# Gathering a third late group on the sync queue by byte offset, with the weight loads moved to the scalar queue

A Trainium2 kernel in raw Bass, reviewed for correctness before it was run.

## The reference

~~~python
import numpy as np
import jax
import jax.numpy as jnp
def _softmax(x, axis=-1):
    return jax.nn.softmax(x, axis=axis)
def _gelu(x):
    return jax.nn.gelu(x, approximate=True)
def _silu(x):
    return jax.nn.silu(x)
def _sigmoid(x):
    return jax.nn.sigmoid(x)
def _layernorm(x, axis=-1, eps=1e-05):
    m = jnp.mean(x, axis=axis, keepdims=True)
    v = jnp.var(x, axis=axis, keepdims=True)
    return (x - m) / jnp.sqrt(v + eps)
def _scatter_add(tgt, idx, src, axis=0):
    return tgt.at[idx].add(src)
def _segment_sum(src, seg, n):
    return jax.ops.segment_sum(src, seg, n)
kernel_name = 'mk_dlrm_tower_d1_rec_r8_2fca9b'
def setup_inputs(seed: int=0):
    np.random.seed(seed)
    _w = jnp.asarray
    def _rec_inputs():
        import jax
        import jax.numpy as jnp
        _tk = jax.random.key(seed)
        dense_ctx = jax.random.normal(jax.random.fold_in(_tk, 190), (512, 16), jnp.float32)
        ids = jnp.stack([jax.random.randint(jax.random.fold_in(_tk, 200 + f), (512,), 0, v, jnp.int32) for f, v in enumerate([12500, 1000, 1000, 1250, 12500, 12500, 12500, 1000, 12500, 1000, 1250, 1250, 1000, 1250, 1000, 1000, 12500, 1250, 12500, 1250, 12500, 1250, 1250, 1000, 1000, 1250, 1250, 1250, 1250, 1250, 1000, 1000])], axis=1)
        tbl_0 = 0.05 * jax.random.normal(jax.random.fold_in(_tk, 500 + 0), (12500, 256), jnp.float32)
        tbl_1 = 0.05 * jax.random.normal(jax.random.fold_in(_tk, 500 + 1), (1000, 256), jnp.float32)
        tbl_2 = 0.05 * jax.random.normal(jax.random.fold_in(_tk, 500 + 2), (1000, 256), jnp.float32)
        tbl_3 = 0.05 * jax.random.normal(jax.random.fold_in(_tk, 500 + 3), (1250, 256), jnp.float32)
        tbl_4 = 0.05 * jax.random.normal(jax.random.fold_in(_tk, 500 + 4), (12500, 256), jnp.float32)
        tbl_5 = 0.05 * jax.random.normal(jax.random.fold_in(_tk, 500 + 5), (12500, 256), jnp.float32)
        tbl_6 = 0.05 * jax.random.normal(jax.random.fold_in(_tk, 500 + 6), (12500, 256), jnp.float32)
        tbl_7 = 0.05 * jax.random.normal(jax.random.fold_in(_tk, 500 + 7), (1000, 256), jnp.float32)
        tbl_8 = 0.05 * jax.random.normal(jax.random.fold_in(_tk, 500 + 8), (12500, 256), jnp.float32)
        tbl_9 = 0.05 * jax.random.normal(jax.random.fold_in(_tk, 500 + 9), (1000, 256), jnp.float32)
        tbl_10 = 0.05 * jax.random.normal(jax.random.fold_in(_tk, 500 + 10), (1250, 256), jnp.float32)
        tbl_11 = 0.05 * jax.random.normal(jax.random.fold_in(_tk, 500 + 11), (1250, 256), jnp.float32)
        tbl_12 = 0.05 * jax.random.normal(jax.random.fold_in(_tk, 500 + 12), (1000, 256), jnp.float32)
        tbl_13 = 0.05 * jax.random.normal(jax.random.fold_in(_tk, 500 + 13), (1250, 256), jnp.float32)
        tbl_14 = 0.05 * jax.random.normal(jax.random.fold_in(_tk, 500 + 14), (1000, 256), jnp.float32)
        tbl_15 = 0.05 * jax.random.normal(jax.random.fold_in(_tk, 500 + 15), (1000, 256), jnp.float32)
        tbl_16 = 0.05 * jax.random.normal(jax.random.fold_in(_tk, 500 + 16), (12500, 256), jnp.float32)
        tbl_17 = 0.05 * jax.random.normal(jax.random.fold_in(_tk, 500 + 17), (1250, 256), jnp.float32)
        tbl_18 = 0.05 * jax.random.normal(jax.random.fold_in(_tk, 500 + 18), (12500, 256), jnp.float32)
        tbl_19 = 0.05 * jax.random.normal(jax.random.fold_in(_tk, 500 + 19), (1250, 256), jnp.float32)
        tbl_20 = 0.05 * jax.random.normal(jax.random.fold_in(_tk, 500 + 20), (12500, 256), jnp.float32)
        tbl_21 = 0.05 * jax.random.normal(jax.random.fold_in(_tk, 500 + 21), (1250, 256), jnp.float32)
        tbl_22 = 0.05 * jax.random.normal(jax.random.fold_in(_tk, 500 + 22), (1250, 256), jnp.float32)
        tbl_23 = 0.05 * jax.random.normal(jax.random.fold_in(_tk, 500 + 23), (1000, 256), jnp.float32)
        tbl_24 = 0.05 * jax.random.normal(jax.random.fold_in(_tk, 500 + 24), (1000, 256), jnp.float32)
        tbl_25 = 0.05 * jax.random.normal(jax.random.fold_in(_tk, 500 + 25), (1250, 256), jnp.float32)
        tbl_26 = 0.05 * jax.random.normal(jax.random.fold_in(_tk, 500 + 26), (1250, 256), jnp.float32)
        tbl_27 = 0.05 * jax.random.normal(jax.random.fold_in(_tk, 500 + 27), (1250, 256), jnp.float32)
        tbl_28 = 0.05 * jax.random.normal(jax.random.fold_in(_tk, 500 + 28), (1250, 256), jnp.float32)
        tbl_29 = 0.05 * jax.random.normal(jax.random.fold_in(_tk, 500 + 29), (1250, 256), jnp.float32)
        tbl_30 = 0.05 * jax.random.normal(jax.random.fold_in(_tk, 500 + 30), (1000, 256), jnp.float32)
        tbl_31 = 0.05 * jax.random.normal(jax.random.fold_in(_tk, 500 + 31), (1000, 256), jnp.float32)
        _rk = jax.random.fold_in(_tk, 7)
        W_top1 = 0.0441942 * jax.random.normal(jax.random.fold_in(_tk, 801), (512, 512), jnp.float32)
        W_top2 = 0.0441942 * jax.random.normal(jax.random.fold_in(_tk, 802), (512, 256), jnp.float32)
        W_top3 = 0.0625 * jax.random.normal(jax.random.fold_in(_tk, 803), (256, 1), jnp.float32)
        b_top1 = jnp.zeros((512,), jnp.float32)
        b_top2 = jnp.zeros((256,), jnp.float32)
        return (dense_ctx, ids, tbl_0, tbl_1, tbl_2, tbl_3, tbl_4, tbl_5, tbl_6, tbl_7, tbl_8, tbl_9, tbl_10, tbl_11, tbl_12, tbl_13, tbl_14, tbl_15, tbl_16, tbl_17, tbl_18, tbl_19, tbl_20, tbl_21, tbl_22, tbl_23, tbl_24, tbl_25, tbl_26, tbl_27, tbl_28, tbl_29, tbl_30, tbl_31, W_top1, b_top1, W_top2, b_top2, W_top3)
    dense_ctx, ids, tbl_0, tbl_1, tbl_2, tbl_3, tbl_4, tbl_5, tbl_6, tbl_7, tbl_8, tbl_9, tbl_10, tbl_11, tbl_12, tbl_13, tbl_14, tbl_15, tbl_16, tbl_17, tbl_18, tbl_19, tbl_20, tbl_21, tbl_22, tbl_23, tbl_24, tbl_25, tbl_26, tbl_27, tbl_28, tbl_29, tbl_30, tbl_31, W_top1, b_top1, W_top2, b_top2, W_top3 = _rec_inputs()
    def _L0_rec_setup():
        import jax, jax.numpy as jnp
        import numpy as np
        B, N, D = (1024, 32, 256)
        key = jax.random.key(seed)
        x = jax.random.normal(key, (B, N, D), dtype=jnp.float32)
        return {'x': x}
    _L0_rec_all = _L0_rec_setup()
    _L0_rec_in = {k: v for k, v in _L0_rec_all.items() if k in ()}
    del _L0_rec_all
    return {'dense_ctx': dense_ctx, 'ids': ids, 'tbl_0': tbl_0, 'tbl_1': tbl_1, 'tbl_2': tbl_2, 'tbl_3': tbl_3, 'tbl_4': tbl_4, 'tbl_5': tbl_5, 'tbl_6': tbl_6, 'tbl_7': tbl_7, 'tbl_8': tbl_8, 'tbl_9': tbl_9, 'tbl_10': tbl_10, 'tbl_11': tbl_11, 'tbl_12': tbl_12, 'tbl_13': tbl_13, 'tbl_14': tbl_14, 'tbl_15': tbl_15, 'tbl_16': tbl_16, 'tbl_17': tbl_17, 'tbl_18': tbl_18, 'tbl_19': tbl_19, 'tbl_20': tbl_20, 'tbl_21': tbl_21, 'tbl_22': tbl_22, 'tbl_23': tbl_23, 'tbl_24': tbl_24, 'tbl_25': tbl_25, 'tbl_26': tbl_26, 'tbl_27': tbl_27, 'tbl_28': tbl_28, 'tbl_29': tbl_29, 'tbl_30': tbl_30, 'tbl_31': tbl_31, 'W_top1': W_top1, 'b_top1': b_top1, 'W_top2': W_top2, 'b_top2': b_top2, 'W_top3': W_top3}
def reference(dense_ctx, ids, tbl_0, tbl_1, tbl_2, tbl_3, tbl_4, tbl_5, tbl_6, tbl_7, tbl_8, tbl_9, tbl_10, tbl_11, tbl_12, tbl_13, tbl_14, tbl_15, tbl_16, tbl_17, tbl_18, tbl_19, tbl_20, tbl_21, tbl_22, tbl_23, tbl_24, tbl_25, tbl_26, tbl_27, tbl_28, tbl_29, tbl_30, tbl_31, W_top1, b_top1, W_top2, b_top2, W_top3):
    import jax
    import jax.numpy as jnp
    def _L0_rec_ref(x):
        import jax, jax.numpy as jnp
        import numpy as np
        B, N, D = (1024, 32, 256)
        b, n, d = x.shape
        iu, ju = jnp.triu_indices(n, k=1)
        dots = jnp.einsum('bnd,bmd->bnm', x, x)
        return dots[:, iu, ju]
    e = jnp.stack([tbl_0[ids[:, 0]], tbl_1[ids[:, 1]], tbl_2[ids[:, 2]], tbl_3[ids[:, 3]], tbl_4[ids[:, 4]], tbl_5[ids[:, 5]], tbl_6[ids[:, 6]], tbl_7[ids[:, 7]], tbl_8[ids[:, 8]], tbl_9[ids[:, 9]], tbl_10[ids[:, 10]], tbl_11[ids[:, 11]], tbl_12[ids[:, 12]], tbl_13[ids[:, 13]], tbl_14[ids[:, 14]], tbl_15[ids[:, 15]], tbl_16[ids[:, 16]], tbl_17[ids[:, 17]], tbl_18[ids[:, 18]], tbl_19[ids[:, 19]], tbl_20[ids[:, 20]], tbl_21[ids[:, 21]], tbl_22[ids[:, 22]], tbl_23[ids[:, 23]], tbl_24[ids[:, 24]], tbl_25[ids[:, 25]], tbl_26[ids[:, 26]], tbl_27[ids[:, 27]], tbl_28[ids[:, 28]], tbl_29[ids[:, 29]], tbl_30[ids[:, 30]], tbl_31[ids[:, 31]]], axis=1)
    z = _L0_rec_ref(e)
    z = z.reshape(z.shape[0], -1)
    h = jnp.concatenate([z, dense_ctx], axis=1)
    h = jnp.maximum(h @ W_top1 + b_top1, 0.0)
    h = jnp.maximum(h @ W_top2 + b_top2, 0.0)
    y = h @ W_top3
    return y
_drawn_inputs = setup_inputs
def setup_inputs(seed=0):
    import zlib
    import numpy as np
    out = dict(_drawn_inputs(seed))
    spreads = {'b_top1': (0.0, 0.1), 'b_top2': (0.0, 0.1)}
    factors = {}
    for name, (base, spread) in spreads.items():
        noise = np.random.default_rng([zlib.crc32(name.encode()), seed]).standard_normal(out[name].shape)
        drawn = base * np.exp(spread * noise) if base else spread * noise
        out[name] = jnp.asarray(drawn.astype(out[name].dtype))
    for name, factor in factors.items():
        out[name] = (out[name] * factor).astype(out[name].dtype)
    return out
~~~

## The kernel before

This version passed the check below.

~~~python
from contextlib import ExitStack
import concourse.bass as bass
from concourse import mybir
F32 = mybir.dt.float32
I32 = mybir.dt.int32
ALU = mybir.AluOpType
ACT = mybir.ActivationFunctionType
P = 128
FIELDS = 32
QUADS = P // FIELDS
BATCH = 512
DIM = 256
CHUNKS = DIM // P
GROUPS = BATCH // QUADS
STEP = 16
PAIRS = STEP // 2
HALF = STEP // 2
STEPS = GROUPS // STEP
BLOCK_STEPS = 2
BLOCK = BLOCK_STEPS * STEP * QUADS
BLOCKS = BATCH // BLOCK
SLOTS = FIELDS // QUADS
H1 = 512
H2 = 256
N1 = H1 // P
N2 = H2 // P
DENSE = 16
SP_GROUPS = (GROUPS - STEP + 2, GROUPS - STEP + 3)
SP_ROWS = len(SP_GROUPS) * P
SP_LOAD = 32
def tower_kernel(nc, ids, sp_ids, tables, dense, w1, w2, vectors, y):
    with ExitStack() as ctx:
        def sb(name, shape, dt=F32):
            return ctx.enter_context(nc.sbuf_tensor(name, shape, dt))
        def psum(name, shape):
            return ctx.enter_context(nc.psum_tensor(name, shape, F32))
        def sem(name):
            return ctx.enter_context(nc.semaphore(name))
        ids_sb = sb("ids_sb", [P, GROUPS + 1], I32)
        idx = sb("idx", [P, GROUPS], I32)
        ident = sb("ident", [P, P])
        rows = sb("rows", [P, STEP, DIM])
        sp_ids_sb = sb("sp_ids_sb", [1, 2, SP_ROWS], I32)
        sp_idx = sb("sp_idx", [1, SP_ROWS], I32)
        sp_rows = sb("sp_rows", [P, len(SP_GROUPS), DIM])
        xt = sb("xt", [P, 2, 2, DIM])
        z = sb("z", [P, SLOTS, BATCH])
        w1_sb = sb("w1_sb", [P, SLOTS, H1])
        w2_sb = sb("w2_sb", [P, N1, H2])
        vec_sb = sb("vec_sb", [P, N1 + 2 * N2])
        h1 = sb("h1", [P, N1, BLOCK])
        h2 = sb("h2", [P, N2, BLOCK])
        y_row = sb("y_row", [1, BATCH])
        b1 = vec_sb[:, 0:N1]
        b2 = vec_sb[:, N1:N1 + N2]
        w3 = vec_sb[:, N1 + N2:N1 + 2 * N2]
        xt_ps = psum("xt_ps", [P, 2, 2, DIM])
        gram_ps = psum("gram_ps", [P, 2, HALF, P])
        act_ps = psum("act_ps", [P, 4, BLOCK])
        dve_ps = psum("dve_ps", [P, 2, BLOCK])
        h1_ps = [act_ps[:, 0, :], act_ps[:, 1, :], act_ps[:, 2, :], dve_ps[:, 0, :]]
        h2_ps = [act_ps[:, 3, :], dve_ps[:, 1, :]]
        y_ps = act_ps[0:1, 0, :]
        ids_loaded = sem("ids_loaded")
        dense_loaded = sem("dense_loaded")
        w1_loaded = sem("w1_loaded")
        w2_loaded = sem("w2_loaded")
        vec_loaded = sem("vec_loaded")
        idx_ready = sem("idx_ready")
        ident_zeroed = sem("ident_zeroed")
        ident_ready = sem("ident_ready")
        rows_landed = [sem(f"rows_landed_{n}") for n in range(STEP)]
        sp_ids_loaded = sem("sp_ids_loaded")
        sp_idx_ready = sem("sp_idx_ready")
        sp_rows_landed = [sem(f"sp_rows_landed_{n}") for n in range(len(SP_GROUPS))]
        transposed = sem("transposed")
        xt_dve = sem("xt_dve")
        xt_act = sem("xt_act")
        gram_done = sem("gram_done")
        z_dve = sem("z_dve")
        z_act = sem("z_act")
        h1_done = sem("h1_done")
        h1_act = sem("h1_act")
        h1_dve = sem("h1_dve")
        h2_done = sem("h2_done")
        h2_act = sem("h2_act")
        h2_dve = sem("h2_dve")
        y_done = sem("y_done")
        y_free = sem("y_free")
        y_stored = sem("y_stored")
        z_by_quad = z[:].rearrange("p s (g q) -> p q g s", q=QUADS)
        def copy_dots(copy, quads, first, slot0, count):
            half, at = slot0 // HALF, slot0 % HALF
            for q in quads:
                for jq in range(QUADS):
                    lo = 1 if jq == 0 else 0
                    j0 = FIELDS * q + SLOTS * jq
                    last = copy(
                        z_by_quad[FIELDS * jq:FIELDS * (jq + 1), q, bass.ds(first, count), lo:SLOTS],
                        gram_ps[FIELDS * q:FIELDS * (q + 1), half, at:at + count, j0 + lo:j0 + SLOTS])
            return last
        block = ctx.enter_context(nc.Block())
        @block.sync
        def _(sp):
            sp.dma_start(ids_sb[:], ids).then_inc(ids_loaded, 16)
            sp.dma_start(sp_ids_sb[:], sp_ids).then_inc(sp_ids_loaded, 16)
            sp.wait_ge(transposed, 2)
            sp.dma_start(z[0:FIELDS, 0, :], dense).then_inc(dense_loaded, 16)
            for n in range(SLOTS):
                sp.wait_ge(transposed, n + 3)
                sp.dma_start(w1_sb[:, n, :], w1[:, n, :]).then_inc(w1_loaded, 16)
            sp.wait_ge(transposed, SLOTS + 3)
            sp.dma_start(w2_sb[:], w2.rearrange("(k p) n -> p k n", p=P)).then_inc(w2_loaded, 16)
            sp.wait_ge(sp_idx_ready, 1)
            for at in range(0, SP_ROWS, SP_LOAD):
                _, row_ids = nc.values_load_multi_w_load_instructions(
                    sp_idx[:, at:at + SP_LOAD], engines=[mybir.EngineType.SP],
                    min_val=0, max_val=tables.shape[0] - 1,
                    skip_runtime_bounds_check_because="each DMA checks its own address against the table's end")
                for n, row_id in enumerate(row_ids):
                    group, p = divmod(at + n, P)
                    sp.dma_start(sp_rows[p:p + 1, group, :],
                                 tables[bass.ds(row_id, 1), :]
                                 ).then_inc(sp_rows_landed[group], 16)
            sp.wait_ge(y_free, 1 + BLOCKS)
            sp.dma_start(y.rearrange("b o -> o b"), y_row[:]).then_inc(y_stored, 16)
            sp.wait_ge(y_stored, 16)
        @block.gpsimd
        def _(pool):
            nc.gpsimd.memset(ident[:], 0.0).then_inc(ident_zeroed, 1)
            pool.wait_ge(ident_zeroed, 1)
            nc.gpsimd.affine_select(out=ident[:], in_=ident[:], compare_op=ALU.not_equal, fill=1.0,
                                    base=0, pattern=[[-1, P]], channel_multiplier=1).then_inc(ident_ready, 1)
            pool.wait_ge(idx_ready, 1)
            for g in range(GROUPS):
                if g in SP_GROUPS:
                    continue
                if g == STEP:
                    pool.wait_ge(idx_ready, 2)
                if g >= STEP:
                    pool.wait_ge(transposed, g - STEP + 1)
                pool.indirect_dma_start(rows[:, g % STEP, :], None, tables,
                                        bass.IndirectOffsetOnAxis(idx[:, g:g + 1], 0)
                                        ).then_inc(rows_landed[g % STEP], 16)
        @block.tensor
        def _(pe):
            def transpose_group(s, n, bank, place, by_sp=None):
                if by_sp is None:
                    x = rows[:, n, :]
                    pe.wait_ge(rows_landed[n], 16 * (s + 1))
                else:
                    x = sp_rows[:, by_sp, :]
                    pe.wait_ge(sp_rows_landed[by_sp], 16 * P)
                for k in range(CHUNKS):
                    last = nc.tensor.transpose(xt_ps[:, bank, place, P * k:P * (k + 1)],
                                               x[:, P * k:P * (k + 1)], ident[:])
                last.then_inc(transposed, 1)
            def gram_group(n, bank, place):
                for k in range(CHUNKS):
                    x = xt[:, bank, place, P * k:P * (k + 1)]
                    last = nc.tensor.matmul(gram_ps[:, n // HALF, n % HALF, :], x, x,
                                            start=(k == 0), stop=(k == CHUNKS - 1))
                return last
            def transpose_pair(s, p, last=False):
                for place in range(2):
                    g = GROUPS - STEP + 2 * p + place
                    transpose_group(s, 2 * p + place, p % 2, place,
                                    SP_GROUPS.index(g) if last and g in SP_GROUPS else None)
            def gram_pair(s, p):
                if p % (HALF // 2) == 0:
                    pe.wait_ge(z_dve, 2 * s + 2 * p // HALF + 1)
                    pe.wait_ge(z_act, 2 * s + 2 * p // HALF + 1)
                pe.wait_ge(xt_act if p % 2 else xt_dve, PAIRS // 2 * s + p // 2 + 1)
                gram_group(2 * p, p % 2, 0)
                gram_group(2 * p + 1, p % 2, 1).then_inc(gram_done, 1)
            def step(s, mlp=None, last=False):
                for p in range(1, PAIRS - last):
                    transpose_pair(s, p, last)
                    gram_pair(s, p - 1)
                    if mlp and p in mlp:
                        mlp[p]()
                if not last:
                    transpose_pair(s + 1, 0)
                    gram_pair(s, PAIRS - 1)
                    return
                transpose_group(s, STEP - 2, 1, 0)
                gram_pair(s, PAIRS - 2)
                transpose_group(s, STEP - 1, 0, 0)
                pe.wait_ge(xt_act, PAIRS // 2 * (s + 1))
                gram_group(STEP - 2, 1, 0)
                pe.wait_ge(xt_dve, PAIRS // 2 * (s + 1) + 1)
                gram_group(STEP - 1, 0, 0).then_inc(gram_done, 1)
            def h1_part(col, features):
                for m in features:
                    for s in range(SLOTS):
                        last = nc.tensor.matmul(h1_ps[m], w1_sb[:, s, P * m:P * (m + 1)],
                                                z[:, s, bass.ds(col, BLOCK)],
                                                start=(s == 0), stop=(s == SLOTS - 1))
                last.then_inc(h1_done, 1)
            def h2_all(b):
                for m in range(N2):
                    for k in range(N1):
                        if m == 0 and k in (0, N1 - 1):
                            pe.wait_ge(h1_dve if k else h1_act, b + 1)
                        last = nc.tensor.matmul(h2_ps[m], w2_sb[:, k, P * m:P * (m + 1)],
                                                h1[:, k, :], start=(k == 0), stop=(k == N1 - 1))
                    last.then_inc(h2_done, 1)
            def y_all(b):
                for m in range(N2):
                    pe.wait_ge(h2_dve if m else h2_act, b + 1)
                    last = nc.tensor.matmul(y_ps[:, :], w3[:, m:m + 1], h2[:, m, :],
                                            start=(m == 0), stop=(m == N2 - 1))
                last.then_inc(y_done, 1)
            def mlp_stages(b, col, halves):
                def first():
                    pe.wait_ge(z_dve, 2 + halves)
                    pe.wait_ge(z_act, 2 + halves)
                    pe.wait_ge(y_free, b + 1)
                    h1_part(col, range(N1 - 1))
                return {1: first, 2: lambda: h1_part(col, [N1 - 1]),
                        4: lambda: h2_all(b), 5: lambda: y_all(b)}
            pe.wait_ge(ident_ready, 1)
            transpose_pair(0, 0)
            step(0)
            pe.wait_ge(dense_loaded, 16)
            pe.wait_ge(w1_loaded, 16 * SLOTS)
            pe.wait_ge(w2_loaded, 16)
            pe.wait_ge(vec_loaded, 16)
            with pe.Fori(0, BLOCKS - 1) as b:
                step(BLOCK_STEPS * b + 1)
                step(BLOCK_STEPS * b + 2, mlp_stages(b, BLOCK * b, 2 * BLOCK_STEPS * (b + 1)))
            step(STEPS - 1, last=True)
            for _, stage in sorted(mlp_stages(BLOCKS - 1, BATCH - BLOCK, 2 * STEPS).items()):
                stage()
        @block.vector
        def _(dve):
            dve.wait_ge(ids_loaded, 16)
            for lo, hi in ((0, STEP), (STEP, GROUPS)):
                nc.vector.tensor_tensor(idx[:, lo:hi], ids_sb[:, lo:hi],
                                        ids_sb[:, GROUPS:GROUPS + 1].to_broadcast([P, hi - lo]),
                                        ALU.add).then_inc(idx_ready, 1)
            dve.wait_ge(sp_ids_loaded, 16)
            nc.vector.tensor_tensor(sp_idx[:], sp_ids_sb[:, 0, :], sp_ids_sb[:, 1, :],
                                    ALU.add).then_inc(sp_idx_ready, 1)
            dve.sem_inc(z_dve, 2)
            dve.sem_inc(y_free, 1)
            def copy_pair(s, p):
                dve.wait_ge(transposed, STEP * s + 2 * p + 2)
                nc.vector.tensor_copy(xt[:, 0], xt_ps[:, 0]).then_inc(xt_dve, 1)
            def dots(s, slot0, count):
                dve.wait_ge(gram_done, PAIRS * s + (slot0 + count) // 2)
                return copy_dots(nc.vector.tensor_copy, (0, 1), STEP * s + slot0, slot0, count)
            def step(s, mlp=None, last=False):
                for p in range(2, PAIRS, 2):
                    copy_pair(s, p)
                    if mlp:
                        mlp[p]()
                    if p == PAIRS // 2:
                        dots(s, 0, HALF).then_inc(z_dve, 1)
                if not last:
                    copy_pair(s + 1, 0)
                    dots(s, HALF, HALF).then_inc(z_dve, 1)
                    return
                dots(s, HALF, HALF // 2)
                dve.wait_ge(transposed, STEP * (s + 1))
                nc.vector.tensor_copy(xt[:, 0, 0], xt_ps[:, 0, 0]).then_inc(xt_dve, 1)
                dots(s, HALF + HALF // 2, HALF // 2).then_inc(z_dve, 1)
            def h1_relu(b):
                m = N1 - 1
                dve.wait_ge(h1_done, 2 * b + 2)
                nc.vector.tensor_scalar(h1[:, m, :], h1_ps[m], b1[:, m:m + 1], 0.0,
                                        ALU.add, ALU.max).then_inc(h1_dve, 1)
            def h2_relu(b):
                dve.wait_ge(h2_done, 2 * b + 2)
                nc.vector.tensor_scalar(h2[:, 1, :], h2_ps[1], b2[:, 1:2], 0.0,
                                        ALU.add, ALU.max).then_inc(h2_dve, 1)
            def y_copy(b):
                dve.wait_ge(y_done, b + 1)
                nc.vector.tensor_copy(y_row[:, bass.ts(b, BLOCK)], y_ps).then_inc(y_free, 1)
            def mlp_stages(b):
                return {2: lambda: h1_relu(b), 4: lambda: h2_relu(b), 6: lambda: y_copy(b)}
            copy_pair(0, 0)
            step(0)
            dve.wait_ge(vec_loaded, 16)
            with dve.Fori(0, BLOCKS - 1) as b:
                step(BLOCK_STEPS * b + 1)
                step(BLOCK_STEPS * b + 2, mlp_stages(b))
            step(STEPS - 1, last=True)
            for _, stage in sorted(mlp_stages(BLOCKS - 1).items()):
                stage()
        @block.scalar
        def _(act):
            act.dma_start(vec_sb[:], vectors).then_inc(vec_loaded, 16)
            act.sem_inc(z_act, 2)
            def copy_pair(s, p):
                act.wait_ge(transposed, STEP * s + 2 * p + 2)
                nc.scalar.copy(xt[:, 1], xt_ps[:, 1]).then_inc(xt_act, 1)
            def dots(s, slot0, count):
                act.wait_ge(gram_done, PAIRS * s + (slot0 + count) // 2)
                return copy_dots(nc.scalar.copy, (2, 3), STEP * s + slot0, slot0, count)
            def step(s, mlp=None, last=False):
                for p in range(1, PAIRS - last, 2):
                    copy_pair(s, p)
                    if p == PAIRS // 2 - 1:
                        dots(s, 0, HALF).then_inc(z_act, 1)
                    if mlp and p in mlp:
                        mlp[p]()
                if not last:
                    dots(s, HALF, HALF).then_inc(z_act, 1)
                    return
                dots(s, HALF, HALF // 2)
                act.wait_ge(transposed, STEP * (s + 1) - 1)
                nc.scalar.copy(xt[:, 1, 0], xt_ps[:, 1, 0]).then_inc(xt_act, 1)
                dots(s, HALF + HALF // 2, HALF // 2).then_inc(z_act, 1)
            def h1_relu(b):
                act.wait_ge(h1_done, 2 * b + 1)
                for m in range(N1 - 1):
                    last = nc.scalar.activation(h1[:, m, :], h1_ps[m], ACT.Relu,
                                                bias=b1[:, m:m + 1])
                last.then_inc(h1_act, 1)
            def h2_relu(b):
                act.wait_ge(h2_done, 2 * b + 1)
                nc.scalar.activation(h2[:, 0, :], h2_ps[0], ACT.Relu,
                                     bias=b2[:, 0:1]).then_inc(h2_act, 1)
            def mlp_stages(b):
                return {1: lambda: h1_relu(b), 3: lambda: h2_relu(b)}
            step(0)
            act.wait_ge(vec_loaded, 16)
            with act.Fori(0, BLOCKS - 1) as b:
                step(BLOCK_STEPS * b + 1)
                step(BLOCK_STEPS * b + 2, mlp_stages(b))
            step(STEPS - 1, last=True)
            for _, stage in sorted(mlp_stages(BLOCKS - 1).items()):
                stage()
def interaction_weights(w_top1):
    import numpy as np
    out = np.zeros((QUADS, FIELDS, SLOTS, w_top1.shape[1]), w_top1.dtype)
    i, j = np.triu_indices(FIELDS, k=1)
    out[j // SLOTS, i, j % SLOTS] = w_top1[:len(i)]
    out[0, :DENSE, 0] = w_top1[len(i):]
    return out.reshape(P, SLOTS, -1)
def kernel(**inputs):
    import numpy as np
    import concourse.bacc as bacc
    from concourse.bass_utils import run_bass_kernel_spmd
    a = {name: np.asarray(x) for name, x in inputs.items()}
    tables = [a[f"tbl_{f}"] for f in range(FIELDS)]
    starts = np.cumsum([0] + [len(t) for t in tables[:-1]]).astype(np.int32)
    ids = a["ids"].reshape(GROUPS, QUADS, FIELDS).transpose(1, 2, 0).reshape(P, GROUPS)
    dense = np.zeros((FIELDS, BATCH), a["dense_ctx"].dtype)
    dense[:DENSE] = a["dense_ctx"].T
    arrays = {
        "ids": np.concatenate([ids, np.tile(starts, QUADS).reshape(P, 1)], axis=1),
        "sp_ids": np.stack([ids[:, list(SP_GROUPS)].T.reshape(SP_ROWS),
                            np.tile(starts, SP_ROWS // FIELDS)])[None],
        "tables": np.concatenate(tables, axis=0),
        "dense": dense,
        "w1": interaction_weights(a["W_top1"]),
        "w2": np.ascontiguousarray(a["W_top2"]),
        "vectors": np.ascontiguousarray(np.concatenate(
            [a[n].reshape(-1, P) for n in ("b_top1", "b_top2", "W_top3")], axis=0).T),
    }
    nc = bacc.Bacc("TRN2", target_bir_lowering=False, num_devices=1)
    args = [nc.dram_tensor(name, x.shape, mybir.dt.from_np(x.dtype), kind="ExternalInput").ap()
            for name, x in arrays.items()]
    y = nc.dram_tensor("y", (BATCH, 1), F32, kind="ExternalOutput").ap()
    tower_kernel(nc, *args, y)
    run = run_bass_kernel_spmd(nc, [arrays], core_ids=[0])
    return run.results[0]["y"]
~~~

## The change

The sync queue now gathers three late groups (114, 115 and 125) row by row, which takes one more group off the GpSimd indirect gather. To keep each row's DMA cheap to issue, VectorE turns row ids into byte offsets beforehand, and the DMAs index flat uint8 views of the table and of the destination, so the loaded register is the address offset itself. The sync queue starts on this as soon as the offsets are ready. The dense, `w1` and `w2` loads move to the scalar queue, spread over its copies in step 0, and the `sp_ids` load moves there too.

~~~diff
--- before.py
+++ after.py
@@ -24,11 +24,13 @@
 H2 = 256
 N1 = H1 // P
 N2 = H2 // P
 DENSE = 16
-SP_GROUPS = (GROUPS - STEP + 2, GROUPS - STEP + 3)
+SP_GROUPS = tuple(GROUPS - STEP + n for n in (2, 3, 13))
 SP_ROWS = len(SP_GROUPS) * P
 SP_LOAD = 32
+ROW_BYTES = DIM * 4
+U8 = mybir.dt.uint8
 def tower_kernel(nc, ids, sp_ids, tables, dense, w1, w2, vectors, y):
     with ExitStack() as ctx:
         def sb(name, shape, dt=F32):
             return ctx.enter_context(nc.sbuf_tensor(name, shape, dt))
@@ -40,9 +42,9 @@
         idx = sb("idx", [P, GROUPS], I32)
         ident = sb("ident", [P, P])
         rows = sb("rows", [P, STEP, DIM])
         sp_ids_sb = sb("sp_ids_sb", [1, 2, SP_ROWS], I32)
-        sp_idx = sb("sp_idx", [1, SP_ROWS], I32)
+        sp_at = sb("sp_at", [1, SP_ROWS], I32)
         sp_rows = sb("sp_rows", [P, len(SP_GROUPS), DIM])
         xt = sb("xt", [P, 2, 2, DIM])
         z = sb("z", [P, SLOTS, BATCH])
         w1_sb = sb("w1_sb", [P, SLOTS, H1])
@@ -50,8 +52,10 @@
         vec_sb = sb("vec_sb", [P, N1 + 2 * N2])
         h1 = sb("h1", [P, N1, BLOCK])
         h2 = sb("h2", [P, N2, BLOCK])
         y_row = sb("y_row", [1, BATCH])
+        sp_rows_u8 = sp_rows[:].bitcast(U8)
+        tables_u8 = tables.rearrange("r d -> (r d)").bitcast(U8)
         b1 = vec_sb[:, 0:N1]
         b2 = vec_sb[:, N1:N1 + N2]
         w3 = vec_sb[:, N1 + N2:N1 + 2 * N2]
         xt_ps = psum("xt_ps", [P, 2, 2, DIM])
@@ -70,9 +74,10 @@
         ident_zeroed = sem("ident_zeroed")
         ident_ready = sem("ident_ready")
         rows_landed = [sem(f"rows_landed_{n}") for n in range(STEP)]
         sp_ids_loaded = sem("sp_ids_loaded")
-        sp_idx_ready = sem("sp_idx_ready")
+        sp_summed = sem("sp_summed")
+        sp_at_ready = sem("sp_at_ready")
         sp_rows_landed = [sem(f"sp_rows_landed_{n}") for n in range(len(SP_GROUPS))]
         transposed = sem("transposed")
         xt_dve = sem("xt_dve")
         xt_act = sem("xt_act")
@@ -102,26 +107,18 @@
         block = ctx.enter_context(nc.Block())
         @block.sync
         def _(sp):
             sp.dma_start(ids_sb[:], ids).then_inc(ids_loaded, 16)
-            sp.dma_start(sp_ids_sb[:], sp_ids).then_inc(sp_ids_loaded, 16)
-            sp.wait_ge(transposed, 2)
-            sp.dma_start(z[0:FIELDS, 0, :], dense).then_inc(dense_loaded, 16)
-            for n in range(SLOTS):
-                sp.wait_ge(transposed, n + 3)
-                sp.dma_start(w1_sb[:, n, :], w1[:, n, :]).then_inc(w1_loaded, 16)
-            sp.wait_ge(transposed, SLOTS + 3)
-            sp.dma_start(w2_sb[:], w2.rearrange("(k p) n -> p k n", p=P)).then_inc(w2_loaded, 16)
-            sp.wait_ge(sp_idx_ready, 1)
+            sp.wait_ge(sp_at_ready, 1)
             for at in range(0, SP_ROWS, SP_LOAD):
-                _, row_ids = nc.values_load_multi_w_load_instructions(
-                    sp_idx[:, at:at + SP_LOAD], engines=[mybir.EngineType.SP],
-                    min_val=0, max_val=tables.shape[0] - 1,
+                _, row_starts = nc.values_load_multi_w_load_instructions(
+                    sp_at[:, at:at + SP_LOAD], engines=[mybir.EngineType.SP],
+                    min_val=0, max_val=(tables.shape[0] - 1) * ROW_BYTES,
                     skip_runtime_bounds_check_because="each DMA checks its own address against the table's end")
-                for n, row_id in enumerate(row_ids):
+                for n, row_start in enumerate(row_starts):
                     group, p = divmod(at + n, P)
-                    sp.dma_start(sp_rows[p:p + 1, group, :],
-                                 tables[bass.ds(row_id, 1), :]
+                    sp.dma_start(sp_rows_u8[p:p + 1, group, :],
+                                 tables_u8[bass.ds(row_start, ROW_BYTES)]
                                  ).then_inc(sp_rows_landed[group], 16)
             sp.wait_ge(y_free, 1 + BLOCKS)
             sp.dma_start(y.rearrange("b o -> o b"), y_row[:]).then_inc(y_stored, 16)
             sp.wait_ge(y_stored, 16)
@@ -239,10 +236,13 @@
                 nc.vector.tensor_tensor(idx[:, lo:hi], ids_sb[:, lo:hi],
                                         ids_sb[:, GROUPS:GROUPS + 1].to_broadcast([P, hi - lo]),
                                         ALU.add).then_inc(idx_ready, 1)
             dve.wait_ge(sp_ids_loaded, 16)
-            nc.vector.tensor_tensor(sp_idx[:], sp_ids_sb[:, 0, :], sp_ids_sb[:, 1, :],
-                                    ALU.add).then_inc(sp_idx_ready, 1)
+            nc.vector.tensor_tensor(sp_at[:], sp_ids_sb[:, 0, :], sp_ids_sb[:, 1, :],
+                                    ALU.add).then_inc(sp_summed, 1)
+            dve.wait_ge(sp_summed, 1)
+            nc.vector.tensor_scalar(sp_at[:], sp_at[:], ROW_BYTES, None,
+                                    ALU.mult).then_inc(sp_at_ready, 1)
             dve.sem_inc(z_dve, 2)
             dve.sem_inc(y_free, 1)
             def copy_pair(s, p):
                 dve.wait_ge(transposed, STEP * s + 2 * p + 2)
@@ -289,19 +289,22 @@
             for _, stage in sorted(mlp_stages(BLOCKS - 1).items()):
                 stage()
         @block.scalar
         def _(act):
+            act.dma_start(sp_ids_sb[:], sp_ids).then_inc(sp_ids_loaded, 16)
             act.dma_start(vec_sb[:], vectors).then_inc(vec_loaded, 16)
             act.sem_inc(z_act, 2)
             def copy_pair(s, p):
                 act.wait_ge(transposed, STEP * s + 2 * p + 2)
                 nc.scalar.copy(xt[:, 1], xt_ps[:, 1]).then_inc(xt_act, 1)
             def dots(s, slot0, count):
                 act.wait_ge(gram_done, PAIRS * s + (slot0 + count) // 2)
                 return copy_dots(nc.scalar.copy, (2, 3), STEP * s + slot0, slot0, count)
-            def step(s, mlp=None, last=False):
+            def step(s, mlp=None, last=False, loads=None):
                 for p in range(1, PAIRS - last, 2):
                     copy_pair(s, p)
+                    if loads:
+                        loads[p]()
                     if p == PAIRS // 2 - 1:
                         dots(s, 0, HALF).then_inc(z_act, 1)
                     if mlp and p in mlp:
                         mlp[p]()
@@ -323,9 +326,16 @@
                 nc.scalar.activation(h2[:, 0, :], h2_ps[0], ACT.Relu,
                                      bias=b2[:, 0:1]).then_inc(h2_act, 1)
             def mlp_stages(b):
                 return {1: lambda: h1_relu(b), 3: lambda: h2_relu(b)}
-            step(0)
+            def load_w1(slots):
+                for n in slots:
+                    act.dma_start(w1_sb[:, n, :], w1[:, n, :]).then_inc(w1_loaded, 16)
+            def load_w2():
+                act.dma_start(z[0:FIELDS, 0, :], dense).then_inc(dense_loaded, 16)
+                act.dma_start(w2_sb[:], w2.rearrange("(k p) n -> p k n", p=P)).then_inc(w2_loaded, 16)
+            step(0, loads={1: lambda: load_w1(range(0, 3)), 3: lambda: load_w1(range(3, 6)),
+                           5: lambda: load_w1(range(6, SLOTS)), 7: load_w2})
             act.wait_ge(vec_loaded, 16)
             with act.Fori(0, BLOCKS - 1) as b:
                 step(BLOCK_STEPS * b + 1)
                 step(BLOCK_STEPS * b + 2, mlp_stages(b))
~~~

## The check

The check is the build for the chip, then a run in the instruction-level simulator with its race detector on. The run must end, and the outputs must be finite and agree with the reference within bounds. The ways it can end:

A. it passes
B. a data race: two accesses to the same memory (SBUF, PSUM or DRAM) that nothing orders, a PSUM bank conflict among them
C. a semaphore race: a wait that different increments can meet, or an increment or clear that is not ordered with a wait and can change what the wait sees
D. deadlock or hang: instructions wait on each other for ever, whether the build finds the cycle, the simulator stops, or the run times out
E. NaN or inf turns up in an output or on the way
F. wrong values: finite, but they differ from the reference by more than the check allows
G. a read of memory that was never written or still holds another tile's data, or an access out of bounds
H. the build refuses the kernel: no space, an operand or instruction that the hardware rules do not allow, or a check of the builder such as low-precision accumulation
I. the chip stops the program with an error

## The review, before the run

**Offset arithmetic.** The tables hold 8·12500 + 13·1250 + 11·1000 = 127250 rows. The Trainium skill's "VectorE: DVE Perf Modes" says integers go through fp32 and are exact only below 2^24. The summed id is below 2^17. The product reaches 127249·1024 = 130302976, above 2^24, but it is a 17-bit integer times a power of two, so fp32 holds it exactly. The int32 result is right.

**`sp_at`.** VectorE writes it twice. The in-place multiply follows `dve.wait_ge(sp_summed, 1)`, and source and destination coincide exactly. SP loads registers only after `sp.wait_ge(sp_at_ready, 1)`, which the second write raises. `sp_ids_sb` is loaded by the first ACT instruction, and VectorE waits for 16. No cycle: ACT issues that load before any wait.

**Byte views.** `sp_rows[:].bitcast(U8)` should give [128, 3, 1024], and the flat table 130304000 bytes. The largest start plus 1024 equals that size exactly, so `bass.ds(row_start, ROW_BYTES)` stays in bounds. No dtype cast arises, so a sync-queue DMA is legal. Two builder points cannot be closed from the code: a bitcast that changes element size must rescale the last dimension, and the destination is [1, 1024] while the source is [1024]. The old pair was [1, 256] on both sides. This place deserves the least trust; a refusal there would come at build.

**Row semaphores.** SP_ROWS is 384, so 12 loads of 32 ids. `divmod(at + n, P)` sends 128 DMAs to each group, raising each `sp_rows_landed` to 2048. PE waits for `16 * P` = 2048, the full total, so no partial count can satisfy it. Each DMA writes its own partition and group once.

**Group 125.** It is slot 13 of the last step. The last step's loop covers p = 1..6, and p = 6, place 1 gives g = 125 with `SP_GROUPS.index` = 2. The two groups transposed outside that loop are slots 14 and 15, still gathered by GpSimd. GpSimd skips 125, so `rows_landed[13]` ends at 7·16, and PE never waits there for 128. Groups 112 and 113 are transposed with `last=False` and are not SP groups. The host builds `sp_ids` in the same tuple order, and `np.tile(starts, 12)` matches p % 32.

**Moved loads.** In step 0, `range(1, PAIRS - last, 2)` is 1, 3, 5, 7, and the `loads` dict has all four keys. `w1` slots are 3 + 3 + 2 = 8, giving 128 against PE's `16 * SLOTS`. Dense and `w2` each reach 16. PE waits on all of these after `step(0)` and before any use. ACT issues them without a wait of its own, so PE's wait cannot block them. Their destinations are first written here, so nothing is overwritten in flight.

**Dense against dots.** The dense DMA writes `z[0:FIELDS, 0, :]` while VectorE and ACT write dots. For jq = 0 `copy_dots` uses `lo = 1`, so partitions 0–31 get only slots 1–7. The other jq values use partitions 32–127. The bytes are disjoint.

**PSUM and old handshakes.** `xt_ps`, `gram_ps`, `act_ps` and `dve_ps` keep their waits (`xt_dve`, `xt_act`, `z_dve`, `z_act`, `y_free`) and counts. The extra work on ACT and VectorE adds delay only. The final `y` store still waits for 1 + 4.

**Space.** One more KiB per partition for `sp_rows`, 3 KiB for `sp_ids_sb`, and 45 semaphores. The row registers are consumed batch by batch, and the old version already ran eight such batches.

**Builder operands.** `tensor_scalar(..., ROW_BYTES, None, ALU.mult)` uses the argument order of the existing relu calls with the second operation dropped, which is plausible.

Chances: A 70%, B 3%, C 1%, D 2%, E 1%, F 4%, G 3%, H 15%, I 1%.

Forecast: A

## The result

The version passed the check. It also gave the right result on a Trainium2 chip.

## Which parts matter

Each of these was run through the same check:

- the change without its part at lines 301 to 327 (from `def step(s, mlp=None, last=False):`) of the kernel before: deadlocked ("DeadlockException: Deadlock detected! / simulate(): machine quiescent with 7 timeline(s) still parked — deadlock: /   core 0 I-1219: parked on SemWait { wait: SyncWait { sync_type: semaphore, id: 143, ant_name: Some("y_free"), wait_mode: sem_ge_imm, wait_value: Some(5), wait_reg: None }, receive_overhead_ns: 0 }")

## Why

**The moved loads arrive, and the scalar queue reaches them.** PE stops after `step(0)` at `pe.wait_ge(dense_loaded, 16)`, then at the `w1_loaded` and `w2_loaded` waits. The counts meet them: 16, then 3 + 3 + 2 = 8 slots giving 128, then 16.

ACT issues in order, so the last loads stand behind `copy_pair(0, 7)`, which waits for `transposed` 16, and behind the first `dots`, which waits for `gram_done` 4. PE raises both inside `step(0)`, and `transposed` stands at 18 when it reaches the dense wait. Hence there is no cycle. Had the last load been put behind the first copy of the loop, which waits for 20, ACT and PE would have held each other (not run).

**The run with a part left out decides that this part is needed.** Without lines 301 to 327, the sync queue has lost the three loads and the scalar queue has not gained them. The one printed waiter is parked on "y_free" with "wait_value: Some(5)". Only the sync block waits for 5, in `sp.wait_ge(y_free, 1 + BLOCKS)`, which follows all its row DMAs.

By the code, PE holds it up, since its dense wait after `step(0)` comes before any MLP stage. VectorE raises `y_free` in `y_copy` only after `y_done`, which PE never issues. PE's own parked line is not printed, so its place is inferred.

**`sp_ids` comes early enough.** VectorE waits for `sp_ids_loaded` before `dve.sem_inc(z_dve, 2)`, and PE needs `z_dve` 1 for its first gram. The load is ACT's first instruction, ahead of every wait. Placed after `copy_pair(0, 3)`, it would have stood behind `transposed` 8, while PE was held at 4 by that gram (not run).

**Byte offsets stay exact.** The Trainium skill's "VectorE: DVE Perf Modes" says integers are computed in fp32, exact only below 2^24. The largest offset, 127249·1024 = 130302976, is above that, but it is a 17-bit number times 2^10 and fits the significand. A product needing more than 24 significant bits would round and fetch from a wrong address (not run).

The second VectorE write follows `dve.wait_ge(sp_summed, 1)`, and SP reads only after `sp.wait_ge(sp_at_ready, 1)`. Letting SP wait on the first increment would race with the multiply (not run).

**Bounds and units.** The last row's start plus 1024 is 130304000, the length of `tables_u8`. Table and `sp_rows_u8` are both counted in bytes. The passing build settles that the views and the one-dimensional source were accepted.

**Row semaphores and group 125.** Each of the three semaphores gets 128 increments of 16, and PE waits for all of them with `16 * P`. Group 125 is slot 13 of the last step, p = 6, place 1, where `last` is set. GpSimd skips it, so `rows_landed[13]` ends at 7·16 = 112 and nobody waits there for 128. A group in slot 14 or 15 would have hung: those are transposed with no `by_sp`, so PE would wait on `rows` (not run).

**Dense beside the dots.** The load now comes after ACT's first dots and can overlap later ones. Both write `z`, but `lo = 1 if jq == 0 else 0` keeps slot 0 of partitions 0 to 31 free. With `lo` at 0 there, copies and load would hit the same bytes (not run).

**Not settled.** The only part left out was the dense, `w1` and `w2` loads on ACT; the `sp_ids` load stayed there. No run isolates the byte views or the third group, and no time is shown.

## On a chip

This version also gave the right result on a Trainium2 chip, so nothing is left open about that result on that run. A point to check for a chip is how the 384 row DMAs land across the engines: the Trainium skill's "DMA: Bandwidth & Descriptors" says a partial semaphore count does not tell which bytes have landed. The code answers that by waiting for the full 2048.

## The review in hindsight

The forecast was right. What decided it was counting each moved load against PE's waits and finding PE's "after `step(0)` and before any use". The run without the ACT part bears out that these loads hold up the end of the kernel.

One argument was too loose: "ACT issues them without a wait of its own, so PE's wait cannot block them." ACT is an in-order queue, and the loads stand behind `copy_pair`, those at p = 5 and 7 also behind `dots`, which wait on `transposed` and `gram_done`, both raised by PE. The conclusion holds because PE raises `transposed` to 18 and finishes all of step 0's grams before its dense wait, past the 16 and the 4 that stand ahead of the loads. The review did not count that.

The space line is also blurred: 3 KiB is the whole of `sp_ids_sb`, whose growth is 1 KiB. This changes nothing.

The doubt about the byte views, with 15% on H, was fair from the code alone; the build accepted them.

## What to carry to other kernels

When loads move from one queue to another, count every increment again against its waits, then list the waits that now stand ahead of each load in the new in-order queue and check that none needs the load itself. The run without the new loads ended in a deadlock whose printed waiter was the wait ahead of the final store, far from the missing loads, so follow a parked wait back through its producers. When VectorE computes addresses, check that products fit fp32's exact integers, counting factors of two apart.
